# A change to a kernel

A Trainium2 kernel in Tile. Each change is traced through the code before it is run; then its result is given, and at the end why.

## The inputs

From the reference program:

~~~python
kernel_name = 'mk_sandwich_d1_jaxref_r4_2e9ffb'
_drawn_inputs = setup_inputs
def setup_inputs(seed: int=0):
    np.random.seed(seed)
    _w = jnp.asarray
    def _L0_attn_setup():
        import math
        import jax, jax.numpy as jnp
        import numpy as np
        N_HEADS = 16
        D_EMBED = 256
        key = jax.random.key(seed)
        ks = jax.random.split(key, 5)
        b, l, d = (2, 512, D_EMBED)
        return {'x': jax.random.normal(ks[0], (b, l, d), dtype=jnp.float32), 'w_in': jax.random.normal(ks[1], (3 * d, d), dtype=jnp.float32) * 0.02, 'b_in': jax.random.normal(ks[2], (3 * d,), dtype=jnp.float32) * 0.02, 'w_out': jax.random.normal(ks[3], (d, d), dtype=jnp.float32) * 0.02, 'b_out': jax.random.normal(ks[4], (d,), dtype=jnp.float32) * 0.02}
    _L0_attn_in = _L0_attn_setup()
    def _L0_ffn_setup():
        import jax, jax.numpy as jnp
        import numpy as np
        B, S, D, F, E, R = (4, 512, 256, 1024, 8, 4)
        key = jax.random.key(seed)
        ks = jax.random.split(key, 8)
        s_in = 1.0 / np.sqrt(D)
        s_ff = 1.0 / np.sqrt(F)
        return {'hidden_states': jax.random.normal(ks[0], (B, S, D), jnp.float32), 'gate_W': jax.random.normal(ks[1], (E, D), jnp.float32) * s_in, 'gate_b': jnp.zeros((E,), jnp.float32), 'wi_W': jax.random.normal(ks[2], (F, D), jnp.float32) * s_in, 'wi_b': jnp.zeros((F,), jnp.float32), 'wo_W': jax.random.normal(ks[3], (D, F), jnp.float32) * s_ff, 'wo_b': jnp.zeros((D,), jnp.float32), 'lora_A': jax.random.normal(ks[4], (E, R, D), jnp.float32) * s_in, 'lora_B': jax.random.normal(ks[5], (E, F, R), jnp.float32) * 0.02}
    _L0_ffn_in = _L0_ffn_setup()
    _d = {'L0_attn_x': _L0_attn_in['x'], 'L0_attn_w_in': _L0_attn_in['w_in'], 'L0_attn_b_in': _L0_attn_in['b_in'], 'L0_attn_w_out': _L0_attn_in['w_out'], 'L0_attn_b_out': _L0_attn_in['b_out'], 'L0_ffn_gate_W': _L0_ffn_in['gate_W'], 'L0_ffn_gate_b': _L0_ffn_in['gate_b'], 'L0_ffn_wi_W': _L0_ffn_in['wi_W'], 'L0_ffn_wi_b': _L0_ffn_in['wi_b'], 'L0_ffn_wo_W': _L0_ffn_in['wo_W'], 'L0_ffn_wo_b': _L0_ffn_in['wo_b'], 'L0_ffn_lora_A': _L0_ffn_in['lora_A'], 'L0_ffn_lora_B': _L0_ffn_in['lora_B']}
    _x0 = _d['L0_attn_x']
    _d['L0_attn_x'] = jax.random.normal(jax.random.fold_in(jax.random.key(seed), 1), (8, 512, 256), dtype=_x0.dtype)
    del _x0
    return _d
def setup_inputs(seed=0):
    import zlib
    import numpy as np
    out = dict(_drawn_inputs(seed))
    spreads = {'L0_ffn_gate_b': (0.0, 0.1), 'L0_ffn_wi_b': (0.0, 0.1), 'L0_ffn_wo_b': (0.0, 0.1)}
    factors = {}
    for name, (base, spread) in spreads.items():
        noise = np.random.default_rng([zlib.crc32(name.encode()), seed]).standard_normal(out[name].shape)
        drawn = base * np.exp(spread * noise) if base else spread * noise
        out[name] = jnp.asarray(drawn.astype(out[name].dtype))
    for name, factor in factors.items():
        out[name] = (out[name] * factor).astype(out[name].dtype)
    return out
~~~

## The kernel

This version passes the check below.

~~~python
from contextlib import ExitStack
import numpy as np
import concourse.bass as bass
import concourse.tile as tile
from concourse import mybir
from concourse._compat import with_exitstack
from concourse.masks import make_identity
F32 = mybir.dt.float32
F32R = mybir.dt.float32r
AF = mybir.ActivationFunctionType
ALU = mybir.AluOpType
AX = mybir.AxisListType
P = 128
H = 16
HD = 16
NE = 8
R = 4
EPS = 1e-5
SCALE = 0.25
@with_exitstack
def kernel_body(
    ctx: ExitStack,
    tc: tile.TileContext,
    x: bass.AP,
    wqk: bass.AP,
    bqk: bass.AP,
    wv: bass.AP,
    bv: bass.AP,
    wout: bass.AP,
    bout: bass.AP,
    wga: bass.AP,
    gb: bass.AP,
    wi: bass.AP,
    lb: bass.AP,
    low: bass.AP,
    wo: bass.AP,
    wob: bass.AP,
    out: bass.AP,
):
    nc = tc.nc
    B, L, D = x.shape
    NC = L // P
    ND = D // P
    F = wi.shape[2]
    NF = F // P
    NG = 2
    NP = 4
    GA = NE + NE * R
    KL = lb.shape[0]
    ER = NE * R
    const = ctx.enter_context(tc.tile_pool(name="const", bufs=1))
    io = ctx.enter_context(tc.tile_pool(name="io", bufs=3))
    work = ctx.enter_context(tc.tile_pool(name="work", bufs=2))
    small = ctx.enter_context(tc.tile_pool(name="small", bufs=2))
    ps_s = ctx.enter_context(tc.tile_pool(name="ps_s", bufs=3, space=bass.MemoryType.PSUM))
    ps_w = ctx.enter_context(tc.tile_pool(name="ps_w", bufs=2, space=bass.MemoryType.PSUM))
    def f32(t):
        return t.bitcast(F32)
    xts = {}
    def load_x(b):
        xts[b] = io.tile([P, NC, D], F32, tag="xt", name=f"xt_{b}")
        nc.sync.dma_start(out=xts[b], in_=x[b].rearrange("(p c) d -> p c d", c=NC))
    def split(hi, lo, src, eng):
        if eng is nc.gpsimd:
            eng.tensor_scalar(hi, src, 1.0, 0.0, ALU.mult, ALU.add)
        else:
            eng.tensor_copy(hi, src)
        eng.tensor_tensor(lo, src, f32(hi), ALU.subtract)
    def flat(t):
        n = len(t.shape) - 1
        if n == 1:
            return t
        names = "abcdef"[:n]
        return t.rearrange(f"p {' '.join(names)} -> p ({' '.join(names)})")
    def weight(name, src, eng, scale=None):
        hi = const.tile(list(src.shape), F32R, tag=f"{name}h", name=f"{name}h")
        lo = const.tile(list(src.shape), F32R, tag=f"{name}l", name=f"{name}l")
        fs, fh, fl = flat(src), flat(hi), flat(lo)
        n = fs.shape[1]
        for i in range(0, n, 1024):
            m = min(1024, n - i)
            t = work.tile([P, 1024], F32, tag="tok", name=f"{name}_{i}")
            nc.sync.dma_start(out=t[:, :m], in_=fs[:, i : i + m])
            split(fh[:, i : i + m], fl[:, i : i + m], t[:, :m], eng)
        return hi, lo
    def on_all_partitions(name, src):
        t = const.tile([P, src.shape[0]], F32, tag=name, name=name)
        nc.sync.dma_start(out=t, in_=src.partition_broadcast(P))
        return t
    load_x(0)
    wqk_h = const.tile([P, ND, 2, NG, P], F32R, tag="wqkh", name="wqkh")
    wqk_l = const.tile([P, ND, 2, NG, P], F32R, tag="wqkl", name="wqkl")
    wqk_f = work.tile([P, ND, 2, NG, P], F32, tag="tok", name="wqk_f")
    for dc in range(ND):
        nc.sync.dma_start(out=wqk_f[:, dc], in_=wqk[:, dc])
    bqk_sb = const.tile([P, 2, NG], F32, tag="bqk", name="bqk")
    nc.sync.dma_start(out=bqk_sb, in_=bqk)
    for dc in range(ND):
        q_f, k_f = flat(wqk_f[:, dc, 0]), flat(wqk_f[:, dc, 1])
        nc.vector.tensor_scalar(q_f, q_f, SCALE, None, ALU.mult)
        split(flat(wqk_h[:, dc]), flat(wqk_l[:, dc]), flat(wqk_f[:, dc]), nc.vector)
    nc.vector.tensor_scalar(bqk_sb[:, 0], bqk_sb[:, 0], SCALE, None, ALU.mult)
    ident = const.tile([P, P], F32, tag="ident", name="ident")
    make_identity(nc, ident)
    mhalf = const.tile([P, NC], F32, tag="mhalf", name="mhalf")
    nc.gpsimd.memset(mhalf, -0.5)
    rank = const.tile([P, NE], F32, tag="rank", name="rank")
    for e in range(NE):
        nc.gpsimd.memset(rank[:, e : e + 1], float(NE - e))
    wv_h, wv_l = weight("wv", wv, nc.gpsimd)
    bv_sb = on_all_partitions("bv", bv)
    load_x(1)
    late = {}
    def late_weights():
        late["wout"] = weight("wout", wout, nc.gpsimd)
        late["bout"] = on_all_partitions("bout", bout)
        yield
        t = work.tile([P, ND, GA], F32, tag="tok", name="wga_f")
        nc.sync.dma_start(out=t, in_=wga)
        wga_hl = const.tile([P, ND, 2, GA], F32R, tag="wga", name="wga")
        nc.vector.tensor_copy(wga_hl[:, :, 0], t)
        nc.vector.tensor_tensor(wga_hl[:, :, 1], t, f32(wga_hl[:, :, 0]), ALU.subtract)
        late["wga"] = wga_hl
        late["gb"] = on_all_partitions("gb", gb)
        yield
        t = work.tile([P, F], F32, tag="tok", name="lb_f")
        nc.sync.dma_start(out=t[:KL], in_=lb)
        low_sb = const.tile([P, 1], F32, tag="low", name="low")
        nc.sync.dma_start(out=low_sb[:KL], in_=low)
        lbs = const.tile([P, F], F32R, tag="lbs", name="lbs")
        hi = work.tile([P, F], F32R, tag="ln", name="lb_h")
        nc.vector.tensor_copy(hi[:KL], t[:KL])
        nc.vector.scalar_tensor_tensor(
            lbs[:KL], f32(hi[:KL]), low_sb[:KL], t[:KL], ALU.mult, ALU.add
        )
        late["lbs"] = lbs
        yield
        late["wi"] = weight("wi", wi, nc.gpsimd)
        yield
        late["wo"] = weight("wo", wo, nc.gpsimd)
        late["wob"] = on_all_partitions("wob", wob)
        yield
    axs_sb = []
    for i in range(2):
        t = const.tile([P, L], F32R, tag=f"axs{i}", name=f"axs{i}")
        nc.vector.memset(f32(t[3 * ER : 4 * ER]), 1.0)
        axs_sb.append(t)
    def split_ps(hi, lo, ps, how, bias=None, relu=False):
        n = ps.shape[1]
        func = AF.Relu if relu else AF.Identity
        kw = {} if bias is None else {"bias": bias}
        if how == "A":
            nc.scalar.activation(hi, ps, func, **kw)
            if relu:
                nc.vector.scalar_tensor_tensor(lo, ps, 0.0, f32(hi), ALU.max, ALU.subtract)
            elif bias is None:
                nc.vector.tensor_tensor(lo, ps, f32(hi), ALU.subtract)
            else:
                nc.vector.scalar_tensor_tensor(lo, ps, bias, f32(hi), ALU.add, ALU.subtract)
        else:
            full = work.tile([P, L], F32, tag="full", name="full", bufs=3)
            nc.scalar.activation(full[:, :n], ps, func, **kw)
            nc.gpsimd.tensor_scalar(hi, full[:, :n], 1.0, 0.0, ALU.mult, ALU.add)
            nc.gpsimd.tensor_tensor(lo, full[:, :n], f32(hi), ALU.subtract)
    def layernorm(src, cs, name, tag="ln"):
        n = len(cs)
        st = small.tile([P, NC, nc.vector.BN_STATS_DIM], F32, tag="st", name=f"st_{name}")
        mv = small.tile([P, NC, nc.vector.BN_AGGR_DIM], F32, tag="mv", name=f"mv_{name}")
        for i, c in enumerate(cs):
            nc.vector.bn_stats(st[:, i, :], src[:, c, :])
            nc.vector.bn_aggr(mv[:, i, :], st[:, i, :])
        yield
        nr = small.tile([P, 2, NC], F32, tag="nr", name=f"nr_{name}")
        nc.gpsimd.tensor_scalar(nr[:, 1, :n], mv[:, :n, 1], 1.0, EPS, ALU.mult, ALU.add)
        nc.gpsimd.tensor_tensor(nr[:, 1, :n], nr[:, 1, :n], mhalf[:, :n], ALU.pow)
        nc.gpsimd.tensor_scalar(nr[:, 0, :n], mv[:, :n, 0], -1.0, 0.0, ALU.mult, ALU.add)
        dst = work.tile([P, NC, D], F32, tag=tag, name=f"ln_{name}")
        for i, c in enumerate(cs):
            nc.gpsimd.tensor_scalar(
                dst[:, c, :], src[:, c, :], nr[:, 0, i : i + 1], nr[:, 1, i : i + 1],
                ALU.add, ALU.mult,
            )
        yield
        return dst
    def transposed(src, cs, dc, name):
        ps = ps_w.tile([P, L], F32, tag="ps", name=f"pst_{name}_{dc}")
        for i, c in enumerate(cs):
            nc.tensor.transpose(
                ps[:, i * P : (i + 1) * P], src[:, c, dc * P : (dc + 1) * P], ident
            )
        return ps[:, : len(cs) * P]
    def three(ps, wh, wl, xh, xl, start=True, stop=True):
        terms = [
            (w, xx)
            for k in range(len(wh))
            for w, xx in ((wh[k], xh[k]), (wh[k], xl[k]), (wl[k], xh[k]))
        ]
        for i, (w, xx) in enumerate(terms):
            nc.tensor.matmul(
                ps, w, xx, start=start and i == 0, stop=stop and i == len(terms) - 1
            )
    state = [{} for _ in range(B)]
    def project(b):
        st = state[b]
        allc = list(range(NC))
        xn = yield from layernorm(xts[b], allc, f"x_{b}")
        xh = work.tile([P, ND, L], F32R, tag="xnh", name=f"xnh_{b}", bufs=1)
        xl = work.tile([P, ND, L], F32R, tag="xnl", name=f"xnl_{b}", bufs=1)
        for dc in range(ND):
            ps = transposed(xn, allc, dc, f"xn_{b}")
            split_ps(xh[:, dc, :], xl[:, dc, :], ps, HOW["xn"])
            yield
        xhs = [xh[:, dc, :] for dc in range(ND)]
        xls = [xl[:, dc, :] for dc in range(ND)]
        for g in range(NG):
            for t in range(2):
                ps = ps_w.tile([P, L], F32, tag="ps", name=f"psqk_{b}_{g}_{t}")
                three(
                    ps,
                    [wqk_h[:, dc, t, g, :] for dc in range(ND)],
                    [wqk_l[:, dc, t, g, :] for dc in range(ND)],
                    xhs, xls,
                )
                hl = work.tile([P, 2, L], F32R, tag="hl", name=f"hl_{b}_{g}_{t}")
                split_ps(
                    hl[:, 0, :], hl[:, 1, :], ps, HOW["qk"], bias=bqk_sb[:, t, g : g + 1]
                )
                rows = work.tile([P, NP, L], F32R, tag="rows", name=f"rows_{b}_{g}_{t}", bufs=4)
                for i in range(2 * NP):
                    head = f32(hl[HD * i : HD * (i + 1)])
                    for u in range(2):
                        src = (head[:, u : u + 1, :].to_broadcast([HD, 2, L]), head)[t]
                        r0 = 64 * (i % 2) + 32 * u
                        nc.sync.dma_start(
                            out=f32(rows[r0 : r0 + 32, i // 2, :]), in_=src
                        )
                st["qk"[t], g] = rows
                yield
        v = work.tile([P, NC, D], F32, tag="v", name=f"v_{b}")
        for c2 in range(NC // 2):
            ps = ps_w.tile([P, 2, D], F32, tag="ps", name=f"psv_{b}_{c2}")
            for i in range(2):
                cols = slice((2 * c2 + i) * P, (2 * c2 + i + 1) * P)
                three(
                    ps[:, i, :],
                    [a[:, cols] for a in xhs], [a[:, cols] for a in xls],
                    [wv_h[:, dc, :] for dc in range(ND)], [wv_l[:, dc, :] for dc in range(ND)],
                )
                yield
            nc.vector.tensor_tensor(
                v[:, 2 * c2 : 2 * c2 + 2, :], ps,
                bv_sb.unsqueeze(1).to_broadcast([P, 2, D]), ALU.add,
            )
        st["v"] = v
    def scores(b, order):
        st = state[b]
        if "esum" not in st:
            st["esum"] = work.tile([P, NC, H], F32, tag="esum", name=f"esum_{b}")
        esum = st["esum"]
        for g, c in order:
            q, k = st["q", g], st["k", g]
            for j in range(NP):
                sc = ps_s.tile([P, 2, L], F32, tag="sc", name=f"sc_{b}_{g}_{c}_{j}")
                for e in range(2):
                    r0 = 64 * e
                    nc.tensor.matmul(
                        sc[:, e, :],
                        q[r0 : r0 + 64, j, c * P : (c + 1) * P],
                        k[r0 : r0 + 64, j, :],
                        start=True, stop=True,
                    )
                nmax = small.tile([P, 2], F32, tag="nmax", name=f"nmax_{b}_{g}_{c}_{j}", bufs=6)
                nc.vector.tensor_reduce(nmax, sc, AX.X, ALU.max, negate=True)
                for e in range(2):
                    h = 8 * g + 2 * j + e
                    nc.scalar.activation(
                        sc[:, e, :], sc[:, e, :], AF.Exp, bias=nmax[:, e : e + 1],
                        accum_out=esum[:, c, h : h + 1],
                    )
                yield
    def attend_and_feed(b, cs):
        st = state[b]
        n = len(cs)
        c0, c1 = cs[0], cs[-1] + 1
        name = f"{b}_{c0}"
        esum, v = st["esum"][:, c0:c1, :], st["v"][:, c0:c1, :]
        asum = small.tile([P, NC, H], F32, tag="asum", name=f"asum_{name}")[:, :n, :]
        nc.vector.reciprocal(asum, esum)
        nc.vector.tensor_mul(asum, esum, asum)
        o = work.tile([P, NC, D], F32, tag="tok", name=f"o_{name}")[:, :n, :]
        nc.gpsimd.tensor_tensor(
            o.rearrange("p c (h d) -> p (c h) d", d=HD),
            v.rearrange("p c (h d) -> p (c h) d", d=HD),
            asum.rearrange("p c h -> p (c h)").unsqueeze(2).to_broadcast([P, n * H, HD]),
            ALU.mult,
        )
        yield
        oh = work.tile([P, ND, L], F32R, tag="oh", name=f"oh_{name}", bufs=1)
        ol = work.tile([P, ND, L], F32R, tag="ol", name=f"ol_{name}", bufs=1)
        rel = list(range(n))
        for dc in range(ND):
            ps = transposed(o, rel, dc, f"o_{name}")
            split_ps(oh[:, dc, : n * P], ol[:, dc, : n * P], ps, HOW["o"])
            yield
        wout_h, wout_l = late["wout"]
        y = work.tile([P, NC, D], F32, tag="tok", name=f"y_{name}")
        for c2 in range(n // 2):
            ps = ps_w.tile([P, 2, D], F32, tag="ps", name=f"psy_{name}_{c2}")
            for i in range(2):
                cols = slice((2 * c2 + i) * P, (2 * c2 + i + 1) * P)
                three(
                    ps[:, i, :],
                    [oh[:, dc, cols] for dc in range(ND)],
                    [ol[:, dc, cols] for dc in range(ND)],
                    [wout_h[:, dc, :] for dc in range(ND)],
                    [wout_l[:, dc, :] for dc in range(ND)],
                )
                yield
            nc.vector.tensor_tensor(
                y[:, 2 * c2 : 2 * c2 + 2, :], ps,
                late["bout"].unsqueeze(1).to_broadcast([P, 2, D]), ALU.add,
            )
        yn = yield from layernorm(y, rel, f"y_{name}")
        x1 = work.tile([P, NC, D], F32, tag="x1", name=f"x1_{name}")
        nc.gpsimd.tensor_tensor(x1[:, :n], xts[b][:, c0:c1], yn[:, :n], ALU.add)
        yield
        x2 = yield from layernorm(x1, rel, f"x1_{name}")
        xh = work.tile([P, ND, L], F32R, tag="x2h", name=f"x2h_{name}", bufs=1)
        xl = work.tile([P, ND, L], F32R, tag="x2l", name=f"x2l_{name}", bufs=1)
        for dc in range(ND):
            ps = transposed(x2, rel, dc, f"x2_{name}")
            split_ps(xh[:, dc, : n * P], xl[:, dc, : n * P], ps, HOW["x2"])
            yield
        wga_hl = late["wga"]
        psg = ps_w.tile([P, NC, 2, GA], F32, tag="ps", name=f"psg_{name}")
        for c in range(n):
            cols = slice(c * P, (c + 1) * P)
            for dc in range(ND):
                nc.tensor.matmul(
                    psg[:, c], xh[:, dc, cols], wga_hl[:, dc], start=(dc == 0), stop=False
                )
                nc.tensor.matmul(
                    psg[:, c, 0], xl[:, dc, cols], wga_hl[:, dc, 0],
                    start=False, stop=(dc == ND - 1),
                )
        yield
        ga = small.tile([P, NC, GA], F32, tag="ga", name=f"ga_{name}")[:, :n]
        nc.vector.tensor_reduce(ga, psg[:, :n].rearrange("p c t m -> p c m t"), AX.X, ALU.add)
        lg = small.tile([P, NC, NE], F32, tag="lg", name=f"lg_{name}")[:, :n]
        nc.vector.tensor_add(
            lg, ga[:, :, :NE], late["gb"].unsqueeze(1).to_broadcast([P, n, NE])
        )
        best = small.tile([P, NC], F32, tag="best", name=f"best_{name}")[:, :n]
        nc.vector.tensor_reduce(best, lg, AX.X, ALU.max)
        nc.vector.tensor_tensor(
            lg, lg, best.unsqueeze(2).to_broadcast([P, n, NE]), ALU.is_equal
        )
        nc.vector.tensor_mul(lg, lg, rank.unsqueeze(1).to_broadcast([P, n, NE]))
        first = small.tile([P, NC], F32, tag="first", name=f"first_{name}")[:, :n]
        nc.vector.tensor_reduce(first, lg, AX.X, ALU.max)
        nc.vector.tensor_tensor(
            lg, lg, first.unsqueeze(2).to_broadcast([P, n, NE]), ALU.is_equal
        )
        ax = small.tile([P, NC, ER], F32, tag="ax", name=f"ax_{name}")[:, :n]
        nc.vector.tensor_tensor(
            ax.rearrange("p c (e r) -> p c e r", r=R),
            ga[:, :, NE:].rearrange("p c (e r) -> p c e r", r=R),
            lg.unsqueeze(3).to_broadcast([P, n, NE, R]),
            ALU.mult,
        )
        ax3 = small.tile([P, NC, 3, ER], F32R, tag="ax3", name=f"ax3_{name}", bufs=2)[:, :n]
        nc.vector.tensor_copy(ax3[:, :, 0], ax)
        nc.vector.tensor_copy(ax3[:, :, 1], ax)
        nc.vector.tensor_tensor(ax3[:, :, 2], ax, f32(ax3[:, :, 0]), ALU.subtract)
        yield
        psa = ps_w.tile([P, L], F32, tag="ps", name=f"psa_{name}")
        for c in range(n):
            nc.tensor.transpose(
                psa[: 3 * ER, c * P : (c + 1) * P],
                f32(ax3[:, c]).rearrange("p t m -> p (t m)"), ident,
            )
        axs = axs_sb[b % 2]
        nc.scalar.activation(axs[: 3 * ER, : n * P], psa[: 3 * ER, : n * P], AF.Copy)
        yield
        (wi_h, wi_l), (wo_h, wo_l), lbs = late["wi"], late["wo"], late["lbs"]
        z = work.tile([P, NC, D], F32, tag="tok", name=f"z_{name}")
        for half in range(n // 2):
            toks = slice(half * 2 * P, (half + 1) * 2 * P)
            hh, hl = [], []
            for f2 in range(NF // 2):
                ps = ps_w.tile([P, 2, 2 * P], F32, tag="ps", name=f"psh_{name}_{half}_{f2}")
                for i in range(2):
                    fs = slice((2 * f2 + i) * P, (2 * f2 + i + 1) * P)
                    three(
                        ps[:, i, :],
                        [wi_h[:, dc, fs] for dc in range(ND)],
                        [wi_l[:, dc, fs] for dc in range(ND)],
                        [xh[:, dc, toks] for dc in range(ND)],
                        [xl[:, dc, toks] for dc in range(ND)],
                        stop=False,
                    )
                    nc.tensor.matmul(
                        ps[:, i, :], lbs[:KL, fs], axs[:KL, toks], start=False, stop=True
                    )
                    yield
                a = work.tile([P, 2, 2 * P], F32R, tag="hTh", name=f"hTh_{name}_{half}_{f2}", bufs=5)
                c = work.tile([P, 2, 2 * P], F32R, tag="hTl", name=f"hTl_{name}_{half}_{f2}", bufs=5)
                split_ps(
                    a.rearrange("p i t -> p (i t)"), c.rearrange("p i t -> p (i t)"),
                    ps.rearrange("p i t -> p (i t)"), HOW["h"], relu=True,
                )
                for i in range(2):
                    hh.append(a[:, i])
                    hl.append(c[:, i])
            yield
            ps = ps_w.tile([P, 2, D], F32, tag="ps", name=f"psz_{name}_{half}")
            for i in range(2):
                cols = slice(i * P, (i + 1) * P)
                for f0 in range(0, NF, 2):
                    three(
                        ps[:, i, :],
                        [hh[f][:, cols] for f in range(f0, f0 + 2)],
                        [hl[f][:, cols] for f in range(f0, f0 + 2)],
                        [wo_h[:, f, :] for f in range(f0, f0 + 2)],
                        [wo_l[:, f, :] for f in range(f0, f0 + 2)],
                        start=(f0 == 0), stop=(f0 == NF - 2),
                    )
                    yield
            nc.vector.tensor_tensor(
                z[:, 2 * half : 2 * half + 2, :], ps,
                late["wob"].unsqueeze(1).to_broadcast([P, 2, D]), ALU.add,
            )
        zn = yield from layernorm(z, rel, f"z_{name}")
        res = work.tile([P, NC, D], F32, tag="res", name=f"res_{name}", bufs=1)
        nc.gpsimd.tensor_tensor(res[:, :n], x1[:, :n], zn[:, :n], ALU.add)
        nc.sync.dma_start(
            out=out[b].rearrange("(p c) d -> p c d", c=NC)[:, c0:c1], in_=res[:, :n]
        )
        yield
    for _ in project(0):
        pass
    def beside(b):
        if b + 2 < B:
            load_x(b + 2)
        if b == 0:
            yield from late_weights()
        if b + 1 < B:
            yield from project(b + 1)
        if b > 0:
            yield from attend_and_feed(b - 1, list(range(NC)))
    def run(steps, filler, ratio):
        owed = 0.0
        for _ in steps:
            owed += ratio
            while owed >= 1:
                owed -= 1
                next(filler, None)
    for b in range(B):
        filler = beside(b)
        if b < B - 1:
            run(scores(b, [(g, c) for g in range(NG) for c in range(NC)]), filler, RATIO)
        else:
            run(scores(b, [(g, c) for g in range(NG) for c in range(2)]), filler, 2 * RATIO)
            for _ in filler:
                pass
            filler = attend_and_feed(b, [0, 1])
            run(scores(b, [(g, c) for g in range(NG) for c in range(2, 4)]), filler, RATIO)
        for _ in filler:
            pass
    for _ in attend_and_feed(B - 1, [2, 3]):
        pass
HOW = {"xn": "A", "qk": "B", "o": "B", "x2": "A", "h": "B"}
RATIO = 2.0
def _k_major(w):
    n, k = w.shape
    return w.T.reshape(k // P, P, n).transpose(1, 0, 2)
def _laid_out(L0_attn_x, L0_attn_w_in, L0_attn_b_in, L0_attn_w_out, L0_attn_b_out,
              L0_ffn_gate_W, L0_ffn_gate_b, L0_ffn_wi_W, L0_ffn_wi_b, L0_ffn_wo_W, L0_ffn_wo_b,
              L0_ffn_lora_A, L0_ffn_lora_B):
    D = L0_attn_x.shape[-1]
    F = L0_ffn_wi_W.shape[0]
    w_in = L0_attn_w_in.reshape(H, 3, HD, D)
    b_in = L0_attn_b_in.reshape(H, 3, HD)
    wqk = w_in[:, :2].swapaxes(0, 1)
    bqk = b_in[:, :2].swapaxes(0, 1).reshape(2, 2, P)
    lb = L0_ffn_lora_B.transpose(0, 2, 1).reshape(-1, F)
    low = np.zeros((3 * NE * R + 2, 1), np.float32)
    low[NE * R : 2 * NE * R] = -1
    low[-1] = -1
    return {
        "x": L0_attn_x,
        "wqk": _k_major(wqk.reshape(-1, D)).reshape(P, D // P, 2, 2, P),
        "bqk": bqk.transpose(2, 0, 1),
        "wv": _k_major(w_in[:, 2].reshape(-1, D)),
        "bv": b_in[:, 2].reshape(-1),
        "wout": _k_major(L0_attn_w_out),
        "bout": L0_attn_b_out,
        "wga": _k_major(np.concatenate([L0_ffn_gate_W, L0_ffn_lora_A.reshape(-1, D)])),
        "gb": L0_ffn_gate_b,
        "wi": _k_major(L0_ffn_wi_W),
        "lb": np.concatenate([lb, lb, lb, L0_ffn_wi_b[None], L0_ffn_wi_b[None]]),
        "low": low,
        "wo": _k_major(L0_ffn_wo_W),
        "wob": L0_ffn_wo_b,
    }
def kernel(**inputs):
    import concourse.bacc as bacc
    from concourse.bass_utils import run_bass_kernel_spmd
    nc = bacc.Bacc("TRN2", target_bir_lowering=False, num_devices=1)
    arrays, args = {}, []
    for name, a in _laid_out(**{k: np.asarray(v) for k, v in inputs.items()}).items():
        a = np.ascontiguousarray(a)
        arrays[f"in_{name}"] = a
        args.append(
            nc.dram_tensor(
                f"in_{name}", a.shape, mybir.dt.from_np(a.dtype), kind="ExternalInput"
            ).ap()
        )
    args.append(
        nc.dram_tensor("out", arrays["in_x"].shape, F32, kind="ExternalOutput").ap()
    )
    with tile.TileContext(nc) as tc:
        kernel_body(tc, *args)
    return run_bass_kernel_spmd(nc, [arrays], core_ids=[0]).results[0]["out"]
~~~

## The check

Each version is built for the chip and then run in the instruction-level simulator with its race detector on. The run must end, and the outputs must be finite and agree with the reference within bounds. A version can fail by a data race, a semaphore race, a deadlock, NaN or inf, wrong values, a read of memory that it has not written, or a refusal by the build. The simulator fills memory that was never written with NaN and refuses most reads of bytes that still belong to an earlier tile. Tile gives a tile its slot at its first write; tiles of one tag take their slots in the order in which the code first writes them, while other ready work may be reordered; a deadlock over slots is found when the kernel is built.

## Change 1, to the kernel above

~~~diff
--- before.py
+++ after.py
@@ -51,6 +51,7 @@
     const = ctx.enter_context(tc.tile_pool(name="const", bufs=1))
     io = ctx.enter_context(tc.tile_pool(name="io", bufs=3))
     work = ctx.enter_context(tc.tile_pool(name="work", bufs=2))
+    unit = ctx.enter_context(tc.tile_pool(name="unit", bufs=2))
     small = ctx.enter_context(tc.tile_pool(name="small", bufs=2))
     ps_s = ctx.enter_context(tc.tile_pool(name="ps_s", bufs=3, space=bass.MemoryType.PSUM))
     ps_w = ctx.enter_context(tc.tile_pool(name="ps_w", bufs=2, space=bass.MemoryType.PSUM))
@@ -79,7 +80,7 @@
         n = fs.shape[1]
         for i in range(0, n, 1024):
             m = min(1024, n - i)
-            t = work.tile([P, 1024], F32, tag="tok", name=f"{name}_{i}")
+            t = work.tile([P, 1024], F32, tag="xn", name=f"{name}_{i}")
             nc.sync.dma_start(out=t[:, :m], in_=fs[:, i : i + m])
             split(fh[:, i : i + m], fl[:, i : i + m], t[:, :m], eng)
         return hi, lo
@@ -90,7 +91,7 @@
     load_x(0)
     wqk_h = const.tile([P, ND, 2, NG, P], F32R, tag="wqkh", name="wqkh")
     wqk_l = const.tile([P, ND, 2, NG, P], F32R, tag="wqkl", name="wqkl")
-    wqk_f = work.tile([P, ND, 2, NG, P], F32, tag="tok", name="wqk_f")
+    wqk_f = work.tile([P, ND, 2, NG, P], F32, tag="xn", name="wqk_f")
     for dc in range(ND):
         nc.sync.dma_start(out=wqk_f[:, dc], in_=wqk[:, dc])
     bqk_sb = const.tile([P, 2, NG], F32, tag="bqk", name="bqk")
@@ -115,7 +116,7 @@
         late["wout"] = weight("wout", wout, nc.gpsimd)
         late["bout"] = on_all_partitions("bout", bout)
         yield
-        t = work.tile([P, ND, GA], F32, tag="tok", name="wga_f")
+        t = work.tile([P, ND, GA], F32, tag="xn", name="wga_f")
         nc.sync.dma_start(out=t, in_=wga)
         wga_hl = const.tile([P, ND, 2, GA], F32R, tag="wga", name="wga")
         nc.vector.tensor_copy(wga_hl[:, :, 0], t)
@@ -123,12 +124,12 @@
         late["wga"] = wga_hl
         late["gb"] = on_all_partitions("gb", gb)
         yield
-        t = work.tile([P, F], F32, tag="tok", name="lb_f")
+        t = work.tile([P, F], F32, tag="xn", name="lb_f")
         nc.sync.dma_start(out=t[:KL], in_=lb)
         low_sb = const.tile([P, 1], F32, tag="low", name="low")
         nc.sync.dma_start(out=low_sb[:KL], in_=low)
         lbs = const.tile([P, F], F32R, tag="lbs", name="lbs")
-        hi = work.tile([P, F], F32R, tag="ln", name="lb_h")
+        hi = work.tile([P, F], F32R, tag="xn", name="lb_h")
         nc.vector.tensor_copy(hi[:KL], t[:KL])
         nc.vector.scalar_tensor_tensor(
             lbs[:KL], f32(hi[:KL]), low_sb[:KL], t[:KL], ALU.mult, ALU.add
@@ -142,11 +143,10 @@
         yield
     axs_sb = []
     for i in range(2):
-        t = const.tile([P, L], F32R, tag=f"axs{i}", name=f"axs{i}")
+        t = const.tile([P, 2 * P], F32R, tag=f"axs{i}", name=f"axs{i}")
         nc.vector.memset(f32(t[3 * ER : 4 * ER]), 1.0)
         axs_sb.append(t)
     def split_ps(hi, lo, ps, how, bias=None, relu=False):
-        n = ps.shape[1]
         func = AF.Relu if relu else AF.Identity
         kw = {} if bias is None else {"bias": bias}
         if how == "A":
@@ -158,37 +158,37 @@
             else:
                 nc.vector.scalar_tensor_tensor(lo, ps, bias, f32(hi), ALU.add, ALU.subtract)
         else:
-            full = work.tile([P, L], F32, tag="full", name="full", bufs=3)
-            nc.scalar.activation(full[:, :n], ps, func, **kw)
-            nc.gpsimd.tensor_scalar(hi, full[:, :n], 1.0, 0.0, ALU.mult, ALU.add)
-            nc.gpsimd.tensor_tensor(lo, full[:, :n], f32(hi), ALU.subtract)
-    def layernorm(src, cs, name, tag="ln"):
-        n = len(cs)
+            full = work.tile(list(ps.shape), F32, tag="full", name="full", bufs=3)
+            nc.scalar.activation(full, ps, func, **kw)
+            nc.gpsimd.tensor_scalar(hi, full, 1.0, 0.0, ALU.mult, ALU.add)
+            nc.gpsimd.tensor_tensor(lo, full, f32(hi), ALU.subtract)
+    def layernorm(src, n, pool, tag, name):
         st = small.tile([P, NC, nc.vector.BN_STATS_DIM], F32, tag="st", name=f"st_{name}")
         mv = small.tile([P, NC, nc.vector.BN_AGGR_DIM], F32, tag="mv", name=f"mv_{name}")
-        for i, c in enumerate(cs):
-            nc.vector.bn_stats(st[:, i, :], src[:, c, :])
-            nc.vector.bn_aggr(mv[:, i, :], st[:, i, :])
+        for c in range(n):
+            nc.vector.bn_stats(st[:, c, :], src[:, c, :])
+            nc.vector.bn_aggr(mv[:, c, :], st[:, c, :])
         yield
         nr = small.tile([P, 2, NC], F32, tag="nr", name=f"nr_{name}")
         nc.gpsimd.tensor_scalar(nr[:, 1, :n], mv[:, :n, 1], 1.0, EPS, ALU.mult, ALU.add)
         nc.gpsimd.tensor_tensor(nr[:, 1, :n], nr[:, 1, :n], mhalf[:, :n], ALU.pow)
         nc.gpsimd.tensor_scalar(nr[:, 0, :n], mv[:, :n, 0], -1.0, 0.0, ALU.mult, ALU.add)
-        dst = work.tile([P, NC, D], F32, tag=tag, name=f"ln_{name}")
-        for i, c in enumerate(cs):
+        dst = pool.tile([P, n, D], F32, tag=tag, name=f"ln_{name}")
+        for c in range(n):
             nc.gpsimd.tensor_scalar(
-                dst[:, c, :], src[:, c, :], nr[:, 0, i : i + 1], nr[:, 1, i : i + 1],
+                dst[:, c, :], src[:, c, :], nr[:, 0, c : c + 1], nr[:, 1, c : c + 1],
                 ALU.add, ALU.mult,
             )
         yield
         return dst
-    def transposed(src, cs, dc, name):
-        ps = ps_w.tile([P, L], F32, tag="ps", name=f"pst_{name}_{dc}")
-        for i, c in enumerate(cs):
-            nc.tensor.transpose(
-                ps[:, i * P : (i + 1) * P], src[:, c, dc * P : (dc + 1) * P], ident
-            )
-        return ps[:, : len(cs) * P]
+    def transposed(src, name):
+        ps = ps_w.tile([P, ND, 2 * P], F32, tag="ps", name=f"pst_{name}")
+        for dc in range(ND):
+            for c in range(2):
+                nc.tensor.transpose(
+                    ps[:, dc, c * P : (c + 1) * P], src[:, c, dc * P : (dc + 1) * P], ident
+                )
+        return ps
     def three(ps, wh, wl, xh, xl, start=True, stop=True):
         terms = [
             (w, xx)
@@ -202,13 +202,13 @@
     state = [{} for _ in range(B)]
     def project(b):
         st = state[b]
-        allc = list(range(NC))
-        xn = yield from layernorm(xts[b], allc, f"x_{b}")
+        xn = yield from layernorm(xts[b], NC, work, "xn", f"x_{b}")
         xh = work.tile([P, ND, L], F32R, tag="xnh", name=f"xnh_{b}", bufs=1)
         xl = work.tile([P, ND, L], F32R, tag="xnl", name=f"xnl_{b}", bufs=1)
-        for dc in range(ND):
-            ps = transposed(xn, allc, dc, f"xn_{b}")
-            split_ps(xh[:, dc, :], xl[:, dc, :], ps, HOW["xn"])
+        for h in range(2):
+            ps = transposed(xn[:, 2 * h : 2 * h + 2], f"xn_{b}_{h}")
+            toks = slice(h * 2 * P, (h + 1) * 2 * P)
+            split_ps(xh[:, :, toks], xl[:, :, toks], ps, HOW["xn"])
             yield
         xhs = [xh[:, dc, :] for dc in range(ND)]
         xls = [xl[:, dc, :] for dc in range(ND)]
@@ -278,62 +278,55 @@
                         accum_out=esum[:, c, h : h + 1],
                     )
                 yield
-    def attend_and_feed(b, cs):
+    def attend_and_feed(b, half):
         st = state[b]
-        n = len(cs)
-        c0, c1 = cs[0], cs[-1] + 1
-        name = f"{b}_{c0}"
-        esum, v = st["esum"][:, c0:c1, :], st["v"][:, c0:c1, :]
-        asum = small.tile([P, NC, H], F32, tag="asum", name=f"asum_{name}")[:, :n, :]
+        name = f"{b}_{half}"
+        cs = slice(2 * half, 2 * half + 2)
+        esum, v = st["esum"][:, cs, :], st["v"][:, cs, :]
+        asum = small.tile([P, 2, H], F32, tag="asum", name=f"asum_{name}")
         nc.vector.reciprocal(asum, esum)
         nc.vector.tensor_mul(asum, esum, asum)
-        o = work.tile([P, NC, D], F32, tag="tok", name=f"o_{name}")[:, :n, :]
+        o = unit.tile([P, 2, D], F32, tag="o", name=f"o_{name}")
         nc.gpsimd.tensor_tensor(
             o.rearrange("p c (h d) -> p (c h) d", d=HD),
             v.rearrange("p c (h d) -> p (c h) d", d=HD),
-            asum.rearrange("p c h -> p (c h)").unsqueeze(2).to_broadcast([P, n * H, HD]),
+            asum.rearrange("p c h -> p (c h)").unsqueeze(2).to_broadcast([P, 2 * H, HD]),
             ALU.mult,
         )
         yield
-        oh = work.tile([P, ND, L], F32R, tag="oh", name=f"oh_{name}", bufs=1)
-        ol = work.tile([P, ND, L], F32R, tag="ol", name=f"ol_{name}", bufs=1)
-        rel = list(range(n))
-        for dc in range(ND):
-            ps = transposed(o, rel, dc, f"o_{name}")
-            split_ps(oh[:, dc, : n * P], ol[:, dc, : n * P], ps, HOW["o"])
+        ps = transposed(o, f"o_{name}")
+        oh = unit.tile([P, ND, 2 * P], F32R, tag="oh", name=f"oh_{name}")
+        ol = unit.tile([P, ND, 2 * P], F32R, tag="ol", name=f"ol_{name}")
+        split_ps(flat(oh), flat(ol), flat(ps), HOW["o"])
+        yield
+        wout_h, wout_l = late["wout"]
+        y = unit.tile([P, 2, D], F32, tag="y", name=f"y_{name}")
+        ps = ps_w.tile([P, 2, D], F32, tag="ps", name=f"psy_{name}")
+        for i in range(2):
+            cols = slice(i * P, (i + 1) * P)
+            three(
+                ps[:, i, :],
+                [oh[:, dc, cols] for dc in range(ND)],
+                [ol[:, dc, cols] for dc in range(ND)],
+                [wout_h[:, dc, :] for dc in range(ND)],
+                [wout_l[:, dc, :] for dc in range(ND)],
+            )
             yield
-        wout_h, wout_l = late["wout"]
-        y = work.tile([P, NC, D], F32, tag="tok", name=f"y_{name}")
-        for c2 in range(n // 2):
-            ps = ps_w.tile([P, 2, D], F32, tag="ps", name=f"psy_{name}_{c2}")
-            for i in range(2):
-                cols = slice((2 * c2 + i) * P, (2 * c2 + i + 1) * P)
-                three(
-                    ps[:, i, :],
-                    [oh[:, dc, cols] for dc in range(ND)],
-                    [ol[:, dc, cols] for dc in range(ND)],
-                    [wout_h[:, dc, :] for dc in range(ND)],
-                    [wout_l[:, dc, :] for dc in range(ND)],
-                )
-                yield
-            nc.vector.tensor_tensor(
-                y[:, 2 * c2 : 2 * c2 + 2, :], ps,
-                late["bout"].unsqueeze(1).to_broadcast([P, 2, D]), ALU.add,
-            )
-        yn = yield from layernorm(y, rel, f"y_{name}")
-        x1 = work.tile([P, NC, D], F32, tag="x1", name=f"x1_{name}")
-        nc.gpsimd.tensor_tensor(x1[:, :n], xts[b][:, c0:c1], yn[:, :n], ALU.add)
-        yield
-        x2 = yield from layernorm(x1, rel, f"x1_{name}")
-        xh = work.tile([P, ND, L], F32R, tag="x2h", name=f"x2h_{name}", bufs=1)
-        xl = work.tile([P, ND, L], F32R, tag="x2l", name=f"x2l_{name}", bufs=1)
-        for dc in range(ND):
-            ps = transposed(x2, rel, dc, f"x2_{name}")
-            split_ps(xh[:, dc, : n * P], xl[:, dc, : n * P], ps, HOW["x2"])
-            yield
+        nc.vector.tensor_tensor(
+            y, ps, late["bout"].unsqueeze(1).to_broadcast([P, 2, D]), ALU.add
+        )
+        x1 = yield from layernorm(y, 2, unit, "x1", f"y_{name}")
+        nc.gpsimd.tensor_tensor(x1, xts[b][:, cs], x1, ALU.add)
+        yield
+        x2 = yield from layernorm(x1, 2, unit, "x2", f"x1_{name}")
+        ps = transposed(x2, f"x2_{name}")
+        xh = unit.tile([P, ND, 2 * P], F32R, tag="x2h", name=f"x2h_{name}")
+        xl = unit.tile([P, ND, 2 * P], F32R, tag="x2l", name=f"x2l_{name}")
+        split_ps(flat(xh), flat(xl), flat(ps), HOW["x2"])
+        yield
         wga_hl = late["wga"]
-        psg = ps_w.tile([P, NC, 2, GA], F32, tag="ps", name=f"psg_{name}")
-        for c in range(n):
+        psg = ps_w.tile([P, 2, 2, GA], F32, tag="ps", name=f"psg_{name}")
+        for c in range(2):
             cols = slice(c * P, (c + 1) * P)
             for dc in range(ND):
                 nc.tensor.matmul(
@@ -344,133 +337,132 @@
                     start=False, stop=(dc == ND - 1),
                 )
         yield
-        ga = small.tile([P, NC, GA], F32, tag="ga", name=f"ga_{name}")[:, :n]
-        nc.vector.tensor_reduce(ga, psg[:, :n].rearrange("p c t m -> p c m t"), AX.X, ALU.add)
-        lg = small.tile([P, NC, NE], F32, tag="lg", name=f"lg_{name}")[:, :n]
+        ga = small.tile([P, 2, GA], F32, tag="ga", name=f"ga_{name}")
+        nc.vector.tensor_reduce(ga, psg.rearrange("p c t m -> p c m t"), AX.X, ALU.add)
+        lg = small.tile([P, 2, NE], F32, tag="lg", name=f"lg_{name}")
         nc.vector.tensor_add(
-            lg, ga[:, :, :NE], late["gb"].unsqueeze(1).to_broadcast([P, n, NE])
-        )
-        best = small.tile([P, NC], F32, tag="best", name=f"best_{name}")[:, :n]
+            lg, ga[:, :, :NE], late["gb"].unsqueeze(1).to_broadcast([P, 2, NE])
+        )
+        best = small.tile([P, 2], F32, tag="best", name=f"best_{name}")
         nc.vector.tensor_reduce(best, lg, AX.X, ALU.max)
         nc.vector.tensor_tensor(
-            lg, lg, best.unsqueeze(2).to_broadcast([P, n, NE]), ALU.is_equal
-        )
-        nc.vector.tensor_mul(lg, lg, rank.unsqueeze(1).to_broadcast([P, n, NE]))
-        first = small.tile([P, NC], F32, tag="first", name=f"first_{name}")[:, :n]
+            lg, lg, best.unsqueeze(2).to_broadcast([P, 2, NE]), ALU.is_equal
+        )
+        nc.vector.tensor_mul(lg, lg, rank.unsqueeze(1).to_broadcast([P, 2, NE]))
+        first = small.tile([P, 2], F32, tag="first", name=f"first_{name}")
         nc.vector.tensor_reduce(first, lg, AX.X, ALU.max)
         nc.vector.tensor_tensor(
-            lg, lg, first.unsqueeze(2).to_broadcast([P, n, NE]), ALU.is_equal
-        )
-        ax = small.tile([P, NC, ER], F32, tag="ax", name=f"ax_{name}")[:, :n]
+            lg, lg, first.unsqueeze(2).to_broadcast([P, 2, NE]), ALU.is_equal
+        )
+        ax = small.tile([P, 2, ER], F32, tag="ax", name=f"ax_{name}")
         nc.vector.tensor_tensor(
             ax.rearrange("p c (e r) -> p c e r", r=R),
             ga[:, :, NE:].rearrange("p c (e r) -> p c e r", r=R),
-            lg.unsqueeze(3).to_broadcast([P, n, NE, R]),
+            lg.unsqueeze(3).to_broadcast([P, 2, NE, R]),
             ALU.mult,
         )
-        ax3 = small.tile([P, NC, 3, ER], F32R, tag="ax3", name=f"ax3_{name}", bufs=2)[:, :n]
+        ax3 = small.tile([P, 2, 3, ER], F32R, tag="ax3", name=f"ax3_{name}")
         nc.vector.tensor_copy(ax3[:, :, 0], ax)
         nc.vector.tensor_copy(ax3[:, :, 1], ax)
         nc.vector.tensor_tensor(ax3[:, :, 2], ax, f32(ax3[:, :, 0]), ALU.subtract)
         yield
-        psa = ps_w.tile([P, L], F32, tag="ps", name=f"psa_{name}")
-        for c in range(n):
+        psa = ps_w.tile([P, 2 * P], F32, tag="ps", name=f"psa_{name}")
+        for c in range(2):
             nc.tensor.transpose(
                 psa[: 3 * ER, c * P : (c + 1) * P],
                 f32(ax3[:, c]).rearrange("p t m -> p (t m)"), ident,
             )
-        axs = axs_sb[b % 2]
-        nc.scalar.activation(axs[: 3 * ER, : n * P], psa[: 3 * ER, : n * P], AF.Copy)
+        axs = axs_sb[half]
+        nc.scalar.activation(axs[: 3 * ER], psa[: 3 * ER], AF.Copy)
         yield
         (wi_h, wi_l), (wo_h, wo_l), lbs = late["wi"], late["wo"], late["lbs"]
-        z = work.tile([P, NC, D], F32, tag="tok", name=f"z_{name}")
-        for half in range(n // 2):
-            toks = slice(half * 2 * P, (half + 1) * 2 * P)
-            hh, hl = [], []
-            for f2 in range(NF // 2):
-                ps = ps_w.tile([P, 2, 2 * P], F32, tag="ps", name=f"psh_{name}_{half}_{f2}")
-                for i in range(2):
-                    fs = slice((2 * f2 + i) * P, (2 * f2 + i + 1) * P)
-                    three(
-                        ps[:, i, :],
-                        [wi_h[:, dc, fs] for dc in range(ND)],
-                        [wi_l[:, dc, fs] for dc in range(ND)],
-                        [xh[:, dc, toks] for dc in range(ND)],
-                        [xl[:, dc, toks] for dc in range(ND)],
-                        stop=False,
-                    )
-                    nc.tensor.matmul(
-                        ps[:, i, :], lbs[:KL, fs], axs[:KL, toks], start=False, stop=True
-                    )
-                    yield
-                a = work.tile([P, 2, 2 * P], F32R, tag="hTh", name=f"hTh_{name}_{half}_{f2}", bufs=5)
-                c = work.tile([P, 2, 2 * P], F32R, tag="hTl", name=f"hTl_{name}_{half}_{f2}", bufs=5)
-                split_ps(
-                    a.rearrange("p i t -> p (i t)"), c.rearrange("p i t -> p (i t)"),
-                    ps.rearrange("p i t -> p (i t)"), HOW["h"], relu=True,
-                )
-                for i in range(2):
-                    hh.append(a[:, i])
-                    hl.append(c[:, i])
-            yield
-            ps = ps_w.tile([P, 2, D], F32, tag="ps", name=f"psz_{name}_{half}")
+        hh, hl = [], []
+        for f2 in range(NF // 2):
+            ps = ps_w.tile([P, 2, 2 * P], F32, tag="ps", name=f"psh_{name}_{f2}")
             for i in range(2):
-                cols = slice(i * P, (i + 1) * P)
-                for f0 in range(0, NF, 2):
-                    three(
-                        ps[:, i, :],
-                        [hh[f][:, cols] for f in range(f0, f0 + 2)],
-                        [hl[f][:, cols] for f in range(f0, f0 + 2)],
-                        [wo_h[:, f, :] for f in range(f0, f0 + 2)],
-                        [wo_l[:, f, :] for f in range(f0, f0 + 2)],
-                        start=(f0 == 0), stop=(f0 == NF - 2),
-                    )
-                    yield
-            nc.vector.tensor_tensor(
-                z[:, 2 * half : 2 * half + 2, :], ps,
-                late["wob"].unsqueeze(1).to_broadcast([P, 2, D]), ALU.add,
-            )
-        zn = yield from layernorm(z, rel, f"z_{name}")
-        res = work.tile([P, NC, D], F32, tag="res", name=f"res_{name}", bufs=1)
-        nc.gpsimd.tensor_tensor(res[:, :n], x1[:, :n], zn[:, :n], ALU.add)
+                fs = slice((2 * f2 + i) * P, (2 * f2 + i + 1) * P)
+                three(
+                    ps[:, i, :],
+                    [wi_h[:, dc, fs] for dc in range(ND)],
+                    [wi_l[:, dc, fs] for dc in range(ND)],
+                    [xh[:, dc, :] for dc in range(ND)],
+                    [xl[:, dc, :] for dc in range(ND)],
+                    stop=False,
+                )
+                nc.tensor.matmul(ps[:, i, :], lbs[:KL, fs], axs[:KL], start=False, stop=True)
+                yield
+            a = work.tile([P, 2, 2 * P], F32R, tag="hTh", name=f"hTh_{name}_{f2}", bufs=5)
+            c = work.tile([P, 2, 2 * P], F32R, tag="hTl", name=f"hTl_{name}_{f2}", bufs=5)
+            split_ps(flat(a), flat(c), flat(ps), HOW["h"][f2], relu=True)
+            for i in range(2):
+                hh.append(a[:, i])
+                hl.append(c[:, i])
+        yield
+        z = unit.tile([P, 2, D], F32, tag="z", name=f"z_{name}")
+        ps = ps_w.tile([P, 2, D], F32, tag="ps", name=f"psz_{name}")
+        for i in range(2):
+            cols = slice(i * P, (i + 1) * P)
+            for f0 in range(0, NF, 2):
+                three(
+                    ps[:, i, :],
+                    [hh[f][:, cols] for f in range(f0, f0 + 2)],
+                    [hl[f][:, cols] for f in range(f0, f0 + 2)],
+                    [wo_h[:, f, :] for f in range(f0, f0 + 2)],
+                    [wo_l[:, f, :] for f in range(f0, f0 + 2)],
+                    start=(f0 == 0), stop=(f0 == NF - 2),
+                )
+                yield
+        nc.vector.tensor_tensor(
+            z, ps, late["wob"].unsqueeze(1).to_broadcast([P, 2, D]), ALU.add
+        )
+        res = yield from layernorm(z, 2, unit, "res", f"z_{name}")
+        nc.gpsimd.tensor_tensor(res, x1, res, ALU.add)
         nc.sync.dma_start(
-            out=out[b].rearrange("(p c) d -> p c d", c=NC)[:, c0:c1], in_=res[:, :n]
-        )
-        yield
+            out=out[b].rearrange("(p c) d -> p c d", c=NC)[:, cs], in_=res
+        )
+        yield
+    per = NG * NC * NP
+    streams = []
+    def stream(steps, n, t0, t1):
+        streams.append([steps, n, t0, t1, 0])
+    def advance(t):
+        for s in streams:
+            steps, n, t0, t1, done = s
+            while s[4] < n * min(1.0, (t - t0) / (t1 - t0)):
+                s[4] += 1
+                next(steps, None)
     for _ in project(0):
         pass
-    def beside(b):
+    stream(late_weights(), 6, *[w for w in WIN["late"]])
+    for b in range(B):
+        t = per * b
+        if b + 1 < B:
+            stream(project(b + 1), 15, t + WIN["project"][0], t + WIN["project"][1])
+        last = b == B - 1
+        for half in range(2):
+            w0, w1 = WIN["last" if last else "attend"][half]
+            stream(attend_and_feed(b, half), 34, t + w0, t + w1)
+    for b in range(B):
         if b + 2 < B:
             load_x(b + 2)
-        if b == 0:
-            yield from late_weights()
-        if b + 1 < B:
-            yield from project(b + 1)
-        if b > 0:
-            yield from attend_and_feed(b - 1, list(range(NC)))
-    def run(steps, filler, ratio):
-        owed = 0.0
-        for _ in steps:
-            owed += ratio
-            while owed >= 1:
-                owed -= 1
-                next(filler, None)
-    for b in range(B):
-        filler = beside(b)
         if b < B - 1:
-            run(scores(b, [(g, c) for g in range(NG) for c in range(NC)]), filler, RATIO)
+            order = [(g, c) for g in range(NG) for c in range(NC)]
         else:
-            run(scores(b, [(g, c) for g in range(NG) for c in range(2)]), filler, 2 * RATIO)
-            for _ in filler:
-                pass
-            filler = attend_and_feed(b, [0, 1])
-            run(scores(b, [(g, c) for g in range(NG) for c in range(2, 4)]), filler, RATIO)
-        for _ in filler:
+            order = [(g, c) for h in range(2) for g in range(NG) for c in range(2 * h, 2 * h + 2)]
+        for i, _ in enumerate(scores(b, order)):
+            advance(per * b + i + 1)
+    for i in range(2 * per):
+        advance(per * B + i)
+    for s in streams:
+        for _ in s[0]:
             pass
-    for _ in attend_and_feed(B - 1, [2, 3]):
-        pass
-HOW = {"xn": "A", "qk": "B", "o": "B", "x2": "A", "h": "B"}
-RATIO = 2.0
+WIN = {
+    "late": (0, 20),
+    "project": (1, 28),
+    "attend": ((32, 56), (40, 64)),
+    "last": ((16, 33), (32, 52)),
+}
+HOW = {"xn": "A", "qk": "B", "o": "B", "x2": "A", "h": "BBBB"}
 def _k_major(w):
     n, k = w.shape
     return w.T.reshape(k // P, P, n).transpose(1, 0, 2)
~~~

### Trace

1. The diff in order.
- Pool `unit` (SBUF, bufs=2) is added.
- Weight staging, `wqk_f`, `wga_f`, `lb_f` and `lb_h` move to `work` tag `xn`, which `project` now shares.
- `axs_sb` shrinks to [128, 256] and is indexed by half.
- `split_ps` makes `full` in the shape of `ps`.
- `layernorm` takes a pool and a count. `transposed` fills [P, ND, 256] for two chunks.
- `attend_and_feed` becomes a two-chunk unit with `unit` tags o, oh, ol, y, x1, x2, x2h, x2l, z, res.
- The driver becomes `stream`/`advance` with windows `WIN`. `HOW["h"]` becomes "BBBB".

2. SBUF space, in bytes per partition, counted here as if each tile were padded to 128 bytes.
- const: wqk 8192, wv 4096, wout 4096, wi 16384, wo 16384, lbs 4096, axs 2048, three biases 3072, wga 640, ident 512, five small ones 640. That makes 60160.
- io: 12288.
- work: xn 8192, full 6144, xnh/xnl 8192, hl 8192, rows 32768, v 8192, esum 512, hTh/hTl 20480. That makes 92672.
- unit: 10 × 4096 = 40960.
- small: about 5376.
- The total is 211456. The Trainium skill's SBUF page gives about 208 KiB usable, so it fits. PSUM is 3 × 2 banks plus 2 banks, which is 8.

3. Operands. `xh[:, :, toks]` and a `ps` of [P, 2, 256] agree in shape, and the "B" path gets flattened pairs. GpSimd reads only `full`, so it never touches PSUM. `axs[:KL]` with KL = 98 reads rows 0..95 from the activation and rows 96 and 97 from the memset. The chunk order inside `transposed` matches `toks`, since half h covers columns 256h to 256h+255. These close.

4. Are names written before they are read? `late_weights` has 5 yields; with n=6 over (0, 20) its sixth step runs at t=17, and the first unit step is at t=33. `project` sets `st["v"]` on its 13th step: 15(t-1)/27 > 12 gives t=23 within the block, before the next `scores`. Unit (b, half) starts after t0 = 32b+32, when all 32 score groups of b are emitted. For b=7 half 0, t0 = 224+16, and `order` puts chunks 0 and 1 of both g first, 16 groups. This holds.

5. Can `lb_f`, `lb_h` and `ln_x_1` block one another in two `xn` slots? `lb_f` and `lb_h` are written and consumed inside one step, and `ln_x_1` is released by transposes that need no `xn` tile. No cycle.

6. Steps of one unit: 1 o; 2 transpose o; 3-4 psy; 5 y and bn_stats; 6 first write of `x1`; 7 residual into x1; 8 bn_stats of x1; 9 x2; 10 transpose x2; 11 psg; 12 routing; 13 axs; 14-21 psh; 22 last split; 23-30 psz; 31 z and bn_stats; 32 `res`; 33 `tensor_tensor(res, x1, res)` and the store; 34 end. The declared 34 agrees.

7. First overlap, (b,0) and (b,1), for b<7: windows of 24, offset 8. The four hTh tiles of (b,0) are all first written by offset 15; (b,1) writes its first at offset 8+11=19. Five slots are not split between two half-filled units. `x1` has two live tiles in two slots. (b+1,0) starts at 32b+64, where (b,1) ends, so ordinary blocks do not build up three units.

8. The last block differs. Unit (6,0) has window 192+32=224 to 248, (6,1) has 232 to 256, and (7,0) has 224+16=240 to 257. From 240 to 248 three units are in flight, two steps per tick for (7,0).
- `axs_sb[0]`: the step 21 reads of (6,0) are emitted by t=239, and (7,0) writes at t=247. This is ordered.
- hTh: (6,1) writes its fourth tile at t=247, (7,0) its first at t=248. This is ordered too.

9. Does `x1` fit three units in two slots? (6,0) and (6,1) each hold one from step 6 to step 33. Step 6 of (7,0) needs 2(t-240) > 5, so t=243. The last read of x1(6,0) is step 33: 34(t-224)/24 > 32 gives t=247. So x1(7,0) is first written in code before x1(6,0) is finished, and its write must wait for step 33 of (6,0). That alone is only a wait, provided the remaining work of (6,0) may go ahead.

10. What does the rest of (6,0) need? Its psz is first written at step 23, t=240, so its PSUM slot precedes the blocked work. Its last layernorm, though, takes `st = small.tile(..., tag="st")` and writes it at step 31: 34(t-224)/24 at t=245 is 29.75, at t=246 it is 31.2, so t=246. Unit (7,0) writes its own `st_x1_7_0` at step 8: 2(t-240) > 7 gives t=244. In tag `st` the tile of (7,0) is therefore first written before `st_z_6_0`.

11. Is that order binding? Tiles of one tag are first written in code order. `st_z_6_0` must follow `st_x1_7_0`. The first write of `st_x1_7_0` is `bn_stats(st[:, c, :], src[:, c, :])` with src = x1(7,0). x1(7,0) waits for the slot of x1(6,0), released after `tensor_tensor(res, x1, res)` of (6,0). That `res` is the layernorm of z(6,0), which needs `st_z_6_0`. The chain closes on itself.

12. Is there another exit? The other x1 slot belongs to (6,1), whose step 33 comes at t=255 and whose own `st_z_6_1` is also behind `st_x1_7_0` in tag `st`. Its psz (t=248) is likewise behind the transpose tile of x2(7,0) (t=245) in tag `ps`. Reordering other ready work frees neither slot. Tags `mv` and `nr` repeat the same crossing.

13. Weighing. Shapes, routing, axs reuse, hTh and the space total close. The `x1` / `st` cycle among units (6,0), (6,1) and (7,0) follows from fixed windows and tag order, so it appears on every schedule while the kernel is built, before any value is computed. The forecast is a deadlock over slots in the last block.

Verdict before the run: it deadlocks (chance of passing: 8 in 100).

### Result

The version deadlocked.

~~~text
DeadlockException: Deadlock detected!
Tile ln_y_7_0_6672 (needed by I-6673, InstTensorScalarPtr from kernel.py::178) is waiting for a slot of tag 'x1' of pool 'unit' (bufs=2); all of that tag's slots are held by ln_y_6_0_6228, ln_y_6_1_6417.
If the tiles on a line above must be live at the same time, raise bufs= for their tag or give some of them another tag.
  line 514, in kernel: with tile.TileContext(nc) as tc:
~~~

## Trying a fix

Steps 9 to 12 found this fault: `ln_y_7_0_6672` is x1(7,0), waiting while `ln_y_6_0_6228` and `ln_y_6_1_6417` hold both `x1` slots, whose release needs statistics tiles ordered behind it. The window start 16 in `WIN["last"]` sets this off.

~~~diff
--- before.py
+++ after.py
@@ -461,5 +461,5 @@
     "project": (1, 28),
     "attend": ((32, 56), (40, 64)),
-    "last": ((16, 33), (32, 52)),
+    "last": ((24, 48), (32, 52)),
 }
 HOW = {"xn": "A", "qk": "B", "o": "B", "x2": "A", "h": "BBBB"}
~~~

Unit (7,0) now starts after t=248, when (6,0) has ended, and (7,1) after t=256, when (6,1) has ended, so at most two units hold `x1`. The four hTh tiles of (7,0) are written by t=263, before the first of (7,1) at t=265. No bytes are added. Untried values remain the risk. Chance of passing: 86 in 100.

The patched version passed the check.

The run confirms that the new window builds without the slot deadlock and that the version's values pass; it was not run on a chip. The patch cures the fault by moving (7,0) past the end of (6,0). It gives up the overlap of those two units. Of the last scores, (7,0) now runs beside 8 ticks where it had 16, and it takes 12 of its 34 steps by t=256 where it had 32. The run does not test a third slot. The printed windows show no second place to mend.

## Why change 1 failed

The deciding rule, from the check's text, is that tiles of one tag are first written in the order of the code. A wait for a slot is harmless unless the work that would free the slot itself depends on the waiting tile, here through `st_z_6_0`, which in tag `st` comes behind `st_x1_7_0`, whose first write reads the waiting tile. The original kernel also had two `x1` buffers, but it drained one `attend_and_feed` before starting the next.

On a chip. The build stops while the instructions are being ordered, so no program exists and nothing reaches a chip.

The trace in hindsight. Steps 9 to 11 decided it, and they hold. Recounting the 33 yields and all the windows gives the same ticks.

Step 3 is false where it says "GpSimd reads only `full`". In `split_ps` it also reads `f32(hi)`, and both are SBUF tiles, so its conclusion about PSUM stands.

The message confirms the waiting tile and the two holders, but not the `st` link, which rests on the printed order. The `ps` crossing of (6,1) in step 12 and the `mv` and `nr` crossings are likewise consistent with the code but not named. The patched version keeps every tile and pool, so its pass settles that the allocation and the shapes were accepted. No output prints the 211456-byte total, which rests on the count in step 2.

To carry over. When generators are interleaved by time windows, count how many are in flight at every tick, including a differently timed last block, against each tag's `bufs`. Where a newer one must wait for a slot, check whether any of its later tiles that depend on the waiting one come, in a shared tag, before tiles that the older one still needs in order to free the slot.
